# A change to a kernel

A Trainium2 kernel in raw Bass. Each change is traced through the code before it is run; then its result is given, and at the end why.

## The inputs

The reference program's inputs, by name, type and shape:

~~~text
x: float32 [8, 256, 128]
ctx_1024: float32 [8, 256, 128]
L0_attn_W_dkv: float32 [128, 32]
L0_attn_W_uk: float32 [32, 512]
L0_attn_W_uv: float32 [32, 512]
L0_attn_W_dq: float32 [128, 64]
L0_attn_W_uq: float32 [64, 512]
L0_attn_W_qr: float32 [64, 256]
L0_attn_W_kr: float32 [128, 32]
L0_attn_W_out: float32 [512, 128]
L0_attn_idx_wq: float32 [128, 256]
L0_attn_idx_wk: float32 [128, 64]
L0_attn_idx_w: float32 [4]
L0_attn_raw_delta: float32 [16]
L0_ffn_gate_w: float32 [8, 128]
L0_ffn_w1: float32 [8, 128, 512]
L0_ffn_b1: float32 [8, 512]
L0_ffn_w2: float32 [8, 512, 128]
L0_ffn_b2: float32 [8, 128]
~~~

## The kernel

This version passes the check below. Parts that the changes do not touch are left out, as marked.

~~~python
from contextlib import ExitStack
import numpy as np
import concourse.bass as bass
from concourse import mybir
from concourse.mybir import EngineType
ALU = mybir.AluOpType
ACT = mybir.ActivationFunctionType
F32 = mybir.dt.float32
BF16 = mybir.dt.bfloat16
U32 = mybir.dt.uint32
F32R = mybir.dt.float32r
I32 = mybir.dt.int32
AX = mybir.AxisListType.X
NB, L, DM = 8, 256, 128
NH, CKV, DR, DH, CQ = 8, 32, 32, 64, 64
WIN, FAR = 64, 32
NIH = 4
# ... lines 18 to 53 left out
def plan():
    at, free = {}, [(step, s) for step in range(2, NB) for s in TILE_SLOTS] + [(NB, s) for s in END_SLOTS]
# ... lines 56 to 61 left out
    gather, first, second, third = {}, {}, {}, {}
    for n in range(SORTED):
        g = GROUP_OF[n]
        if g < LAST:
            step, s = ends[g]
            s += 2 + 2 * (n - GROUPS[g][0][0])
            for table, late in ((gather, 0), (first, SUM_LATE), (second, MEAN_LATE), (third, NORM_LATE)):
                table[step + (s + late) // NS, (s + late) % NS] = n
    return at, gather, first, second, third
TILE_AT, GATHER_AT, SUM_AT, MEAN_AT, NORM_AT = plan()
ALONE = min(k for (step, _), (g, k) in TILE_AT.items() if g == LAST and step == NB)
def constants():
# ... lines 74 to 77 left out
    def cut(t, n):
        s = np.arange(n)[None, :]
        return np.where(s <= t - WIN, 3e38, np.where(s > t, -1e30 * (1 + s / 256.0), -3e38))
    c["cut_a"] = cut(64 + p[:, None], 128)
    c["cut_b"] = cut(192 + p[:64, None], 192)
# ... lines 83 to 88 left out
    two = lambda a, b: np.stack([a, b], 3).reshape(128, -1)
    co, si = np.cos(ang) * fac, np.sin(ang) * fac
    c["cos2"], c["sin2"] = two(co, co), two(si, si)
    c["ssin2"], c["scos2"] = two(-si, si), two(-co, co)
# ... lines 93 to 128 left out
class Sig:
    def __init__(self, sem, per, lead=0):
        self.sem, self.per, self.lead = sem, per, lead
    def at(self, n, k):
        return (n + self.lead) * self.per + k
class Own:
    def __init__(self, eng, sig):
        self.eng, self.sig, self.n, self.k = eng, sig, 0, 0
    def batch(self, s, n):
        self.n = n
        if s < 0:
            assert self.k in (0, self.sig.per), (self.sig.sem.name, self.k, self.sig.per)
            self.k = 0
    def did(self, ins):
        ins.then_inc(self.sig.sem, 1)
        self.k += 1
        return self.k
    def wait(self, k):
        self.eng.wait_ge(self.sig.sem, self.sig.at(self.n, k))
# ... lines 148 to 150 left out
class Inst:
    def __init__(self, n, par, half):
        self.n, self.par, self.half = n, par, half
        self.first, self.last = (isinstance(n, int) and n == k for k in (0, NB - 1))
# ... lines 155 to 158 left out
C_BY = "".join(by for _, by in C_USES)
def build(nc, io, out):
    ctx = ExitStack()
    with ctx:
        sb = lambda name, shape, dt=F32: ctx.enter_context(nc.sbuf_tensor(name, shape, dt))
        pb = lambda name: ctx.enter_context(nc.psum_tensor(name, [128, 512], F32))
        def sig(name, per, lead=0):
            return Sig(ctx.enter_context(nc.semaphore(name)), per, lead)
        con = constants()
        cat, parts = {}, []
        at = 0
# ... lines 170 to 180 left out
        C = lambda name, rows=128: cst[0:rows, cat[name][0]:cat[name][1]]
# ... lines 182 to 192 left out
        idxw = sb("idxw", [128, NIH])
# ... lines 194 to 206 left out
        ra, rb = sb("ra", [128, NIH, 128]), sb("rb", [64, NIH, 192])
        sa, sbb = sb("sa", [128, 128]), sb("sbb", [64, 192])
# ... lines 209 to 213 left out
        g1, g2 = sb("g1", [128, 256]), sb("g2", [128, 256])
# ... lines 215 to 225 left out
        rot_t = g1[:, 0:192]
# ... lines 227 to 251 left out
        before, ones = sb("before", [128, 128], BF16), sb("ones", [128, 128], BF16)
# ... lines 253 to 262 left out
        wt, ht = sb("wt", [128, NW, WB]), sb("ht", [128, 2, 4, 128])
        hs = qall[:, 0, :].rearrange("p (u f c) -> p u f c", u=2, f=4)
        accd, gg = [xr[:, n % 2, :, :] for n in DENSE], sb("gg", [128, len(DENSE), 2, NE])
        ot, gb = sb("ot", [128, NO, DM]), sb("gb", [128, NG, 4, DM])
        fst, fmv, fln = sb("fst", [128, 2, 6]), sb("fmv", [128, 2, 2]), sb("fln", [128, 6, 2])
        bG, bS = pb("bG"), pb("bS")
        bM = pb("bM")
        TURNED, LATENT, WEIGHED = 0, 256, 384
        bW = [pb("bW0"), pb("bW1")]
        bC = pb("bC")
        bH = pb("bH")
        bR = pb("bR")
        d_weights, d_out_weights, d_delta, d_late, d_tables = (
            sig(n, 0) for n in ("d_weights", "d_out_weights", "d_delta", "d_late", "d_tables"))
        d_x = [sig(f"d_x{i}", 16) for i in range(2)]
        d_cx = [sig(f"d_cx{i}", 32) for i in range(2)]
        d_put = [sig(f"d_put{i}", 32, 1) for i in range(2)]
        d_ck = sig("d_ck", 16 * len(WINDOWS))
        d_lat = [sig(f"d_lat{i}", 96) for i in range(2)]
        d_idx = [sig(f"d_idx{i}", 16) for i in range(2)]
        d_out = [sig(f"d_out{i}", 16, 1) for i in range(2)]
        w_full, w_free = sig("w_full", 7), sig("w_free", 7)
        s_prep = sig("s_prep", 14)
        s_rot, s_sin, s_dl = (sig(n, 1) for n in ("s_rot", "s_sin", "s_dl"))
        s_zero = sig("s_zero", 1)
        s_pass = sig("s_pass", 0)
        a_full = sig("a_full", 15, 2)
# ... lines 290 to 296 stand in the diff
        own_ga = sig("own_ga", 24, 1)
        g_kv, g_q = sig("g_kv", 1, 1), sig("g_q", 2, 1)
        g_spl, g_top = sig("g_spl", 5, 1), sig("g_top", 1, 1)
        o_ready = sig("o_ready", 6, 2)
        g_full = sig("g_full", 12, 2)
        g_out = sig("g_out", 12, 1)
        s_full = sig("s_full", 16, 1)
        s_max = sig("s_max", 16, 1)
        s_exp = sig("s_exp", 16, 1)
        s_rec = sig("s_rec", 16, 1)
        s_nrm = sig("s_nrm", 16, 1)
        m_full = sig("m_full", 17, 2)
        m_out = sig("m_out", 17, 1)
        c_full = sig("c_full", len(C_USES), 2)
        c_freeA = sig("c_freeA", C_BY.count("A"), 1)
        c_freeV = sig("c_freeV", C_BY.count("V"), 1)
        r_ks, r_qs = sig("r_ks", 2, 1), sig("r_qs", 2, 1)
        r_k, r_q = sig("r_k", 1, 1), sig("r_q", 1, 1)
        ln_st, ln_rs, ln_root = (sig(n, 2, 1) for n in ("ln_st", "ln_rs", "ln_root"))
        own_vc = sig("own_vc", 14, 1)
        own_ac = sig("own_ac", 2, 1)
        own_gc = sig("own_gc", 4, 1)
        r_v = sig("r_v", 4, 1)
        c_x1, c_x2 = sig("c_x1", 1, 1), sig("c_x2", 1, 1)
        c_av = sig("c_av", 2, 2)
        c_ret = sig("c_ret", 2, 1)
# ... lines 323 to 349 left out
        def program(stage_a, stage_b, stage_c, stage_d, tile_list, fetch, tile, collect, summed, means, normed, dense_first, dense_second, dense_end):
# ... lines 351 to 370 left out
            for step in range(-2, NB + 1):
                def batch(k):
                    n = step + k
                    return Inst(n, n % 2, n // 2) if 0 <= n < NB else None
                for s in range(NS):
                    def run(f, at_, k, lead, low=0):
                        for own, i in ((at_ + lead, batch(k)), (at_ + lead - NS, batch(k + 1))):
                            if i is not None and own >= low:
# ... lines 379 to 381 left out
                    def part(q):
                        if (step, s) in TILE_AT:
                            tile(*TILE_AT[step, s], q)
                    if step == 0 and s == 1:
                        for own in (1, 1.5):
                            stage_a(own, batch(1))
# ... lines 388 to 392 left out
                    part(0)
# ... lines 394 to 399 left out
                    part(1)
                    if step == 0 and s == 0:
                        for own in (-1, 0):
                            stage_a(own, batch(1))
# ... lines 404 to 432 left out
        def _(sp):
            for s_ in d_put + d_out:
                sp.sem_inc(s_.sem, s_.per * s_.lead)
            def load(group, count, pairs):
                for dst, src in pairs:
                    sp.dma_start(dst, src).then_inc(group.sem, 16)
                assert 16 * len(pairs) == count
            at_ = cat["ident"]
            raw = io["raw_delta"].rearrange("(o n) -> o n", o=1)
            load(d_delta, DELTA, (
                (dl[:, 0, 0:16], raw.broadcast_to([128, 16])),
                (dl[:, 0, 16:17], raw.rearrange("o (n k) -> o n k", k=1).broadcast_to([8, 16, 1])),
# ... lines 445 to 457 left out
            load(d_tables, TABLES, (
                (cst[:, at_[1]:], con_dram[:, at_[1]:]),
                (idxw[:, :], io["idx_w"].rearrange("(o n) -> o n", o=1).broadcast_to([128, NIH])),
            ))
            def stage_a(s, i):
# ... lines 463 to 466 left out
                if s == 13:
                    row = slots_dram[i.par]
                    put = row[0:128 * FAR].rearrange("(p j) -> p j", j=FAR)
                    sp.wait_ge(a_slot.sem, a_slot.at(i.n, 2))
# ... lines 471 to 473 left out
                if s == 17:
                    row = slots_dram[i.par]
                    sp.wait_ge(d_put[i.par].sem, d_put[i.par].at(i.half, 32))
                    sp.wait_ge(o_ready.sem, o_ready.at(i.n - 1, 6))
                    sp.dma_start(sidx[:, :], row.rearrange("(o n) -> o n", o=1).broadcast_to([128, (L - WIN) * FAR])).then_inc(d_idx[i.par].sem, 16)
                if s == 17:
                    sp.wait_ge(a_free.sem, a_free.at(i.n, 10))
# ... lines 481 to 483 left out
            def stage_b(s, i):
# ... lines 485 to 488 left out
                if s == int(s) + 0.25 and T0 <= int(s) + 1 < NT:
                    g = int(s) + 1 - T0
                    sp.wait_ge(g_out.sem, g_out.at(i.n, g + 1))
# ... lines 492 to 558 left out
            def normed(n):
                sp.wait_ge(f_ln.sem, f_ln.at(n, 2))
                sp.dma_start(out[n].rearrange("(t p) d -> p t d", p=128), acc[:, n % 2, :, :]).then_inc(d_out[n % 2].sem, 16)
            def dense_first(v):
                if 0 < v and v + NW - 1 < UNITS:
                    load_expert(v + NW - 1)
            def dense_second(v):
                pass
            def dense_end(d):
                n = DENSE[d]
                sp.wait_ge(e_ln.sem, e_ln.at(d, 2))
                sp.dma_start(out[n].rearrange("(t p) d -> p t d", p=128), accd[d][:, :, :]).then_inc(d_out[n % 2].sem, 16)
            program(stage_a, stage_b, stage_c, stage_d, tile_list, fetch, tile, collect, summed, means, normed, dense_first, dense_second, dense_end)
            for s_ in d_out:
                sp.wait_ge(s_.sem, s_.at(NB // 2 - 1, 16))
        @block.gpsimd
        def _(pool):
            for s_ in (own_ga, g_kv, g_q, g_spl, own_gc, r_k, r_q, r_v):
                pool.sem_inc(s_.sem, s_.per * s_.lead)
            nc.gpsimd.memset(kdn[:, :, 32:96], 0.0).then_inc(s_zero.sem, 1)
            nc.gpsimd.memset(cnm[:, :, :, :], 0.0).then_inc(s_zero.sem, 1)
            nc.gpsimd.memset(high[:, :], 0xFFFFF000).then_inc(s_zero.sem, 1)
            nc.gpsimd.memset(zt, 0.0).then_inc(s_zero.sem, 1)
            pool.wait_ge(s_zero.sem, 4)
            pool.wait_ge(s_rot.sem, 1)
            TT = nc.gpsimd.tensor_tensor
# ... lines 585 to 592 stand in the diff
                    pool.wait_ge(g_spl.sem, g_spl.at(i.n - 1, 5))
                    a = oa.did(TT(ktab[:, :, 32:64], kr[:, :, :], ka[:, :, :], ALU.add))
                    b = oa.did(TT(ktab[:, :, 64:80], kr[:, :, 16:32], ka[:, :, 16:32], ALU.add))
                    b = oa.did(TT(ktab[:, :, 80:96], kr[:, :, 0:16], ka[:, :, 0:16], ALU.add))
                    c = oa.did(nc.gpsimd.tensor_copy(kdn[:, :, 0:32], ktab[:, :, 0:32]))
                    oa.wait(b)
                    d = oa.did(TT(kg1[:, :, :], ktab[:, :, 32:64], rot_c[:, 2, :, :], ALU.mult))
                    e = oa.did(TT(kg2[:, :, :], ktab[:, :, 64:96], rot_s[:, 2, :, :], ALU.mult))
                    oa.wait(e)
                    TT(kdn[:, :, 96:128], kg1[:, :, :], kg2[:, :, :], ALU.add).then_inc(g_kv.sem, 1)
                if s in (7, 9):
                    t = (s - 7) // 2
                    if i.first and t == 1:
                        oa.wait(oa.k)
                        pool.wait_ge(g_q.sem, g_q.at(i.n, 1))
                        pool.wait_ge(v_q.sem, 1)
                        pool.sem_inc(own_ga.sem, 9)
                        oa.k += 9
                        pool.sem_inc(g_q.sem, 1)
                        return
                    pool.wait_ge(a_soft.sem, a_soft.at(i.n, t + 1))
                    pool.wait_ge(a_full.sem, a_full.at(i.n, 0))
                    a = oa.did(TT(pr[:, t, :], pr[:, t, :], pa[:, t, :], ALU.add))
                    oa.wait(a)
                    n4 = hv(pr[:, t, :])
                    pool.wait_ge(g_q.sem, g_q.at(i.n, t))
                    for kind in range(2):
# ... lines 620 to 623 left out
                        a = oa.did(TT(hv(g1[:, :]), n4, c4, ALU.mult))
                        for h in range(2):
                            b = oa.did(TT(hv(g2[:, :])[:, :, h, :], n4[:, :, 1 - h, :], s4[:, :, h, :], ALU.mult))
                        oa.wait(b)
                        u, v = (g[:, :].rearrange("p (h d) -> p h d", d=32) for g in (g1, g2))
                        if kind == 0:
                            oa.did(TT(qn[:, t, :, 32:64], u, v, ALU.add))
                            oa.did(TT(qn[:, t, :, 64:96], u, v, ALU.add))
                        else:
                            TT(qn[:, t, :, 96:128], u, v, ALU.add).then_inc(g_q.sem, 1)
                if s == 11:
# ... lines 635 to 637 left out
                    pool.wait_ge(g_top.sem, g_top.at(i.n, 1))
                    TT(krest[:, :], table, ktop[:, :], ALU.subtract).then_inc(g_spl.sem, 1)
                    pool.wait_ge(g_spl.sem, g_spl.at(i.n, 1))
                    two = lambda ap: ap.rearrange("p (t c) -> p t c", t=2)
# ... lines 642 to 644 left out
                    nc.gpsimd.tensor_copy(kstk[0:64, i.par, :, :], two(ktop[0:64, :])).then_inc(g_spl.sem, 1)
                    pool.wait_ge(g_spl.sem, g_spl.at(i.n, 4))
                    nc.gpsimd.tensor_copy(kstk[64:128, i.par, :, :], two(krest[0:64, :])).then_inc(g_spl.sem, 1)
# ... lines 648 to 650 left out
            def rotate(dst, src, cos, sin, t1, t2, done):
                cs, sn = (C(n).rearrange("p (t c) -> p t c", t=2) for n in (cos, sin))
                pairs = lambda ap: ap.rearrange("p t (c e) -> p t c e", e=2)
                oc.did(TT(t1[:, :, :], src, cs, ALU.mult))
                oc_last = None
                TT(pairs(t2[:, :, :])[:, :, :, 0], pairs(src)[:, :, :, 1], pairs(sn)[:, :, :, 0], ALU.mult)
                oc_last = oc.did(TT(pairs(t2[:, :, :])[:, :, :, 1], pairs(src)[:, :, :, 0], pairs(sn)[:, :, :, 1], ALU.mult))
                oc.wait(oc_last)
                TT(dst, t1[:, :, :], t2[:, :, :], ALU.add).then_inc(done.sem, 1)
            def stage_c(s, i):
                oc.batch(-1 if s < FIRST_C else 0, i.n)
# ... lines 662 to 666 left out
                if s == 0:
                    pool.wait_ge(c_av.sem, c_av.at(i.n - 1, 2))
                    pool.sem_inc(s_pass.sem, 1)
# ... lines 670 to 707 left out
            os_ = Own(pool, own_gf)
            def summed(n):
# ... lines 710 to 712 left out
                os_.batch(-1, n)
# ... lines 714 to 717 left out
                os_.wait(os_.did(TT(a, rows[:, 0, :, :], rows[:, 1, :, :], ALU.add)))
                TT(a, a, x2[:, n, :, :], ALU.add).then_inc(f_sum.sem, 1)
# ... lines 720 to 734 left out
            assert (oa.k, oc.k) == (own_ga.per, own_gc.per), ("own_ga", oa.k, own_ga.per)
        @block.tensor
        def _(pe):
            for s_ in (a_full, g_full, s_full, m_full, c_full, c_av, r_full):
                pe.sem_inc(s_.sem, s_.per * s_.lead)
            MM = nc.tensor.matmul
            ident = C("ident")
            def flip(dst, src, n, lo=0):
                return MM(dst, src, ident[lo:lo + n, lo:lo + n], is_transpose=True, start=True, stop=True)
# ... lines 744 to 785 left out
            def stage_a(s, i):
                p = i.par
                def bank(u):
                    if u >= 2:
                        pe.wait_ge(a_free.sem, a_free.at(i.n, u - 1))
                    else:
                        pe.wait_ge(a_free.sem, a_free.at(i.n - 1, 14 + u))
                    return bW[(u + p) % 2]
                full = lambda ins: ins.then_inc(a_full.sem, 1)
                if s == 0:
# ... lines 796 to 800 left out
                    if i.first:
                        absorb()
                if s == 1:
                    w = bank(1)
                    if i.first:
                        pe.wait_ge(d_late.sem, LATE)
                    pe.wait_ge(a_free.sem, a_free.at(i.n, 1))
# ... lines 808 to 811 left out
                if s == 1.5:
                    w = bank(2)
                    full(MM(w[:, 0:192], iwk[:, :], xT[:, 0:192], start=True, stop=True))
                    if i.first:
                        query_weights()
                if s == 3:
                    pe.wait_ge(a_free.sem, a_free.at(i.n, 3))
# ... lines 819 to 835 left out
                if s in (5, 5.5):
                    if i.first:
# ... lines 838 to 841 left out
                if s == 6:
# ... lines 843 to 846 left out
                    if i.first:
# ... lines 848 to 862 left out
            def gather(i, tile):
                p, g = i.par, tile - T0
                if tile % 2 == 0:
                    pe.wait_ge(o_ready.sem, o_ready.at(i.n, g // 2 + 1))
                if g == 0:
                    pe.wait_ge(g_spl.sem, g_spl.at(i.n, 5))
                pe.wait_ge(g_out.sem, g_out.at(i.n, g))
# ... lines 870 to 873 left out
                else:
                    products = [(kspl[:, p, part, :], 0) for part in range(2)]
# ... lines 876 to 881 left out
            def scores(i, tile):
                p, g = i.par, tile - T0
                if tile == 0 or tile > T0:
                    pe.wait_ge(s_max.sem, s_max.at(i.n, tile))
# ... lines 886 to 894 left out
                pe.wait_ge(g_out.sem, g_out.at(i.n, g + 1))
# ... lines 896 to 903 left out
            def turn(i, tile):
                pe.wait_ge(s_nrm.sem, s_nrm.at(i.n, tile + 1))
# ... lines 906 to 924 left out
            def stage_b(s, i):
                if s < 0:
                    return
                if s == 0:
                    pe.wait_ge(a_free.sem, a_free.at(i.n, 15))
# ... lines 930 to 938 left out
                if 1 <= s <= NT + 1:
                    pe.wait_ge(m_out.sem, m_out.at(i.n, s - 1))
                    pe.sem_inc(s_pass.sem, 1)
# ... lines 942 to 950 left out
            def stage_c(s, i):
                p = i.par
                def emptied(use, n=i.n):
                    u = C_AT[use]
                    f = c_freeA if C_BY[u] == "A" else c_freeV
# ... lines 956 to 969 left out
                if s in (-2, -1.5):
                    t = int(2 * s + 4)
                    if i.first and t == 0:
                        pe.wait_ge(w_free.sem, 7)
                    w = bank(f"keys{t}")
                    pe.wait_ge(r_ks.sem, r_ks.at(i.n, 2))
# ... lines 976 to 1000 left out
                if s in (4.5, 9):
                    t = s // 9
                    w = bank(f"queries{int(t)}")
                    pe.wait_ge(r_qs.sem, r_qs.at(i.n, 2))
# ... lines 1005 to 1024 left out
            def stage_d(s, i):
# ... lines 1026 to 1032 left out
                if s == 2 and i.n in DENSE:
                    pe.sem_inc(r_full.sem, 1)
# ... lines 1035 to 1055 left out
            def first(g, k):
# ... lines 1057 to 1081 left out
            def tile(g, k, q):
                n = GROUPS[g][1]
                if not alone(g, k):
# ... lines 1085 to 1088 left out
                    if q == 1 and 0 <= k + 1 < n:
                        first(g, k + 1)
                else:
                    if q == 0 and 0 <= k + 1 < n:
                        first(g, k + 1)
# ... lines 1094 to 1135 left out
        def _(act):
            for s_ in (a_free, a_soft, own_aa, s_exp, m_out, c_freeA, c_ret, ln_rs, own_ac, r_ex, own_ad, f_rs):
                act.sem_inc(s_.sem, s_.per * s_.lead)
# ... lines 1139 to 1146 left out
            def empty(k, pairs):
                act.wait_ge(w_full.sem, k)
                for dst, src in pairs:
                    last = copy(dst, src)
# ... lines 1151 to 1156 left out
                heads = absq[:, :].rearrange("q (c j n) -> q j c n", j=2, n=CKV)
                for j in range(2):
                    last = AC(heads[:, j, :, :], (bM, bC)[j][0:CQ, 0:128].rearrange("q (c n) -> q c n", c=4), ACT.Copy,
                              scale=SCALE)
                last.then_inc(w_free.sem, 1)
            oa = Own(act, own_aa)
            oc = Own(act, own_ac)
            def stage_a(s, i):
                p = i.par
                full = lambda u: act.wait_ge(a_full.sem, a_full.at(i.n, u + 1))
                free = lambda ins: ins.then_inc(a_free.sem, 1)
                ring = lambda u: bW[(u + p) % 2]
                oa.batch(s, i.n)
                if s == 0:
                    full(0)
                    free(copy(xT[:, :], ring(0)[:, 0:256]))
                    if i.first:
                        absorbed()
                if s == 1:
                    full(1)
                    free(copy(qiT[:, :, :], ring(1)[:, 0:384].rearrange("p (c n) -> p c n", c=2)))
                if s == 1.5:
                    full(2)
                    free(copy(kiT[:, :], ring(2)[:, 0:192]))
                    if i.first:
                        empty(5, [(wq_all[:, :], bG[:, :])])
                if s == 3:
# ... lines 1184 to 1190 stand in the diff
                        full(5 + r)
                        free(AC(rb[:, r::2, :], ring(5 + r)[0:64, 0:384].rearrange("p (c n) -> p c n", c=2), ACT.Relu))
                if s in (5, 5.5):
                    for t in [int(2 * s) - 10]:
                        full(7 + t)
                        w = ring(7 + t)
                        act.wait_ge(g_q.sem, g_q.at(i.n - 1, t + 1))
                        act.wait_ge(a_full.sem, a_full.at(i.n, 0))
                        copy(qn[:, t, :, 0:32], w[:, 0:256].rearrange("p (h c) -> p h c", c=32))
                        k = oa.did(AC(pa[:, t, :], w[:, 256:512], ACT.Abs))
                        free(AC(pr[:, t, :], w[:, 256:512], ACT.Relu))
                        oa.wait(k)
                        k = oa.did(AC(pa[:, t, :], pa[:, t, :], ACT.Exp, scale=-1.0))
                        oa.wait(k)
                        AC(pa[:, t, :], pa[:, t, :], ACT.Ln, bias=1.0).then_inc(a_soft.sem, 1)
                if s == 6:
                    full(9)
                    w = ring(9)
                    kv = w[:, 0:128].rearrange("p (t c) -> p t c", t=2)
                    act.wait_ge(g_spl.sem, g_spl.at(i.n, 0))
                    if not i.first:
                        act.wait_ge(d_ck.sem, d_ck.at(i.n - 1, 16 * len(WINDOWS)))
                    copy(ktab[:, :, 0:32], kv[:, :, 0:32])
                    k = oa.did(AC(ka[:, :, :], kv[:, :, 32:64], ACT.Abs))
                    free(AC(kr[:, :, :], kv[:, :, 32:64], ACT.Relu))
                    oa.wait(k)
# ... lines 1217 to 1219 left out
                if s == 7 and i.first:
# ... lines 1221 to 1223 left out
                if s == 9:
                    full(10)
                    copy(kd[:, p, :], ring(10)[:, 0:256]).then_inc(a_free.sem, 1)
                if s in (12, 12.5, 14, 14.5):
                    t = (int(s) - 12) // 2
                    for hg in [int(2 * s) % 2]:
                        u = 11 + 2 * t + hg
                        full(u)
                        dst = qall[:, p, 1024 * t:1024 * t + 1024].rearrange("p (t h) -> p h t", h=NH)[:, 4 * hg:4 * hg + 4, :]
                        free(copy(dst, ring(u)[:, :].rearrange("p (h t) -> p h t", h=4)))
            def stage_b(s, i):
# ... lines 1235 to 1237 left out
                if s == int(s):
                    if s < NT:
                        act.wait_ge(s_max.sem, s_max.at(i.n, s + 1))
                        act.wait_ge(s_nrm.sem, s_nrm.at(i.n, s - 1))
# ... lines 1242 to 1263 left out
            def rsqrt_start(i, k):
                act.wait_ge(ln_st.sem, ln_st.at(i.n, k))
                m = oc.did(AC(lnv[:, 1, :], lnv[:, 0, :], ACT.Ln))
                oc.wait(m)
                AC(lnv[:, 2, :], lnv[:, 1, :], ACT.Exp, scale=-0.5).then_inc(ln_rs.sem, 1)
            def stage_c(s, i):
                full = lambda use: act.wait_ge(c_full.sem, c_full.at(i.n, C_AT[use] + 1))
                free = lambda ins: ins.then_inc(c_freeA.sem, 1)
                oc.batch(-1 if s < FIRST_C else 0, i.n)
# ... lines 1273 to 1286 left out
                if s in (4.5, 9):
                    full("queries0" if s == 4.5 else "queries1")
                    for v in range(4):
                        last = AC(qV[:, :, v, :], bC[:, :].rearrange("p (g c) -> p g c", g=4), ACT.Copy,
                                  scale=C("variant")[:, v:v + 1])
# ... lines 1292 to 1298 left out
            od = Own(act, own_ad)
# ... lines 1300 to 1319 left out
                pass
            def summed(n):
                pass
            def means(n):
                act.wait_ge(f_st.sem, f_st.at(n, 1))
                od.batch(-1, n)
                od.wait(od.did(AC(fln[:, 1, :], fln[:, 0, :], ACT.Ln)))
                AC(fln[:, 2, :], fln[:, 1, :], ACT.Exp, scale=-0.5).then_inc(f_rs.sem, 1)
            def normed(n):
                pass
            def dense_first(v):
                if v >= 2:
                    act.wait_ge(e_second.sem, e_second.at(v - 2, 1))
                t = TILES + v
                for half in range(2):
                    act.wait_ge(e_first.sem, e_first.at(v, half + 1))
                    w = (bH, bG)[half]
                    for f in range(2):
                        b = FF + 2 * half + f
                        last = AC(hs[:, v % 2, 2 * half + f, :], w[:, 256 * f:256 * f + 256], ACT.Relu, bias=wt[:, t % NW, b:b + 1])
                    last.then_inc(e_h.sem, 1)
            def dense_second(v):
                pass
            def dense_end(d):
                means(DENSE[d])
            program(stage_a, stage_b, stage_c, stage_d, tile_list, fetch, tile, collect, summed, means, normed, dense_first, dense_second, dense_end)
# ... lines 1346 to 1352 stand in the diff
            prep = Own(dve, s_prep)
            def link(ins):
                prep.wait(prep.did(ins))
            dve.wait_ge(s_zero.sem, 4)
            nc.vector.memset(rank_t[0:32, :], 1.0)
            dve.wait_ge(s_sin.sem, 1)
            link(TS(dl[:, 2, :], dl[:, 1, :], 1.0, None, ALU.add))
            link(nc.vector.reciprocal(dl[:, 1, :], dl[:, 2, :]))
            link(TS(dl[:, 2, :], dl[:, 1, :], -2 * np.pi, np.pi, ALU.mult, ALU.add))
            link(TS(dl[:, 2, :], dl[:, 2, :], 3.1415925, -3.1415925, ALU.min, ALU.max))
            TS(dl[:, 3, :], dl[:, 1, :], -np.pi, None, ALU.mult).then_inc(s_dl.sem, 1)
            dve.wait_ge(s_sin.sem, 3)
            link(TT(dl[:, 1, :], dl[:, 5, :], dl[:, 5, :], ALU.mult))
            link(TS(dl[:, 0, :], dl[:, 1, :], -2.0, 1.0, ALU.mult, ALU.add))
            link(TS(dl[:, 1, :], dl[:, 4, :], -1.0, None, ALU.mult))
            wide = lambda ap: ap.rearrange("p (g d) -> p g d", d=16)
            cd, sd = (dl[:, k:k + 1, 0:16].broadcast_to([128, 12, 16]) for k in (0, 1))
            rc, rs = (r[:, :, :, :].rearrange("p k t (h d) -> p (k t h) d", d=16) for r in (rot_c, rot_s))
            rt = wide(rot_t[:, :])
            dve.wait_ge(d_tables.sem, TABLES)
            link(TT(rc, wide(C("cos2")), cd, ALU.mult))
            link(TT(rt, wide(C("sin2")), sd, ALU.mult))
            link(TT(rc, rc, rt, ALU.subtract))
            link(TT(rs, wide(C("ssin2")), cd, ALU.mult))
            link(TT(rt, wide(C("scos2")), sd, ALU.mult))
            TT(rs, rs, rt, ALU.add).then_inc(s_rot.sem, 1)
            dve.wait_ge(s_rot.sem, 1)
            dve.wait_ge(d_late.sem, LATE)
            def ranks():
                for lo in (32, 64):
                    r = slice(lo, lo + 32)
                    link(TS(rank_u[r, :], C("rank_a")[r, :], dl[r, 0, 16:17], None, ALU.mult))
                    last = STT(rank_t[r, :], C("rank_b")[r, :], dl[r, 1, 16:17], rank_u[r, :], ALU.mult, ALU.add)
# ... lines 1386 to 1388 left out
                nc.vector.tensor_copy(before[:, :], C("before"))
                dve.wait_ge(s_rot.sem, 2)
                assert prep.k == s_prep.per, prep.k
            def second_half():
                oq = Own(dve, own_vq)
                hv = lambda ap: ap.rearrange("p (h a d) -> p h a d", a=2, d=16)
                dve.wait_ge(a_soft.sem, a_soft.at(0, 2))
                oq.wait(oq.did(TT(pr[:, 1, :], pr[:, 1, :], pa[:, 1, :], ALU.add)))
                n4 = hv(pr[:, 1, :])
                one, two = (r[:, :, :].rearrange("p t d -> p (t d)") for r in (r1, r2))
                u, v = (r.rearrange("p (h d) -> p h d", d=32) for r in (one, two))
                for kind in range(2):
# ... lines 1401 to 1404 left out
                    oq.did(TT(hv(one), n4, c4, ALU.mult))
                    for h in range(2):
                        k = oq.did(TT(hv(two)[:, :, h, :], n4[:, :, 1 - h, :], s4[:, :, h, :], ALU.mult))
                    oq.wait(k)
                    if kind == 0:
                        oq.did(TT(qn[:, 1, :, 32:64], u, v, ALU.add))
                        oq.did(TT(qn[:, 1, :, 64:96], u, v, ALU.add))
                    else:
                        TT(qn[:, 1, :, 96:128], u, v, ALU.add).then_inc(v_q.sem, 1)
            def top_keys(i):
                dve.wait_ge(g_kv.sem, g_kv.at(i.n, 1))
                dve.wait_ge(g_spl.sem, g_spl.at(i.n - 1, 5))
                TT(ktop[:, :].bitcast(U32), ktab[:, :, :].rearrange("p t c -> p (t c)").bitcast(U32), high[:, 0:1].broadcast_to([128, 192]),
                   ALU.bitwise_and).then_inc(g_top.sem, 1)
            ov, oc = Own(dve, own_va), Own(dve, own_vc)
            def settled():
                dve.sem_inc(s_pass.sem, 1)
            flat = lambda ap: ap.rearrange("p t c -> p (t c)")
            twice = lambda x: x[:, :, :].rearrange("p t (g o d) -> p (t g) o d", g=4, o=1).broadcast_to([128, 8, 2, 32])
            def split(top, rest, x, done, first):
                mask = high[:, 0:1].rearrange("p (a b c) -> p a b c", a=1, b=1) if len(x.shape) == 4 else high[:, 0:1]
                TT(top.bitcast(U32), x.bitcast(U32), mask.broadcast_to(list(x.shape)), ALU.bitwise_and).then_inc(done.sem, 1)
                dve.wait_ge(done.sem, first)
                TT(rest, x, top, ALU.subtract).then_inc(done.sem, 1)
            def weighted(raw, dst, cut, n):
                k = ov.did(TS(dst, raw[:, 0, :], idxw[0:n, 0:1], None, ALU.mult))
                for h in range(1, NIH):
# ... lines 1432 to 1442 stand in the diff
                v8_, i8_ = v[:, 8 * r:8 * r + 8], idx[:, 8 * r:8 * r + 8]
                if what == 0:
                    ins = nc.vector.max(v8_, s_)
                elif what == 1:
                    ins = nc.vector.max_index(i8_, v8_, s_)
                else:
# ... lines 1449 to 1459 stand in the diff
                    top_keys(i)
                for d in range(2) if s == int(s) else ():
                    ka_, kb_ = 2 * (s - 5) + d, 2 * (s - 6) + d
                    if 0 <= ka_ < 11:
                        top(i, ka_, top_a, sa[:, :], va, ia)
                    if 0 <= kb_ < 11:
                        top(i, kb_, top_b, sbb[:, :], vb, ib)
                if s == 12:
                    dve.wait_ge(d_put[1 - i.par].sem, d_put[1 - i.par].at(i.half - 1 + i.par, 32))
                    dve.wait_ge(top_a.sem, top_a.at(i.n, 11))
                    nc.vector.tensor_copy(ja[:, :], ia[:, :]).then_inc(a_slot.sem, 1)
                    dve.wait_ge(top_b.sem, top_b.at(i.n, 11))
                    nc.vector.tensor_copy(jb[:, :], ib[:, :]).then_inc(a_slot.sem, 1)
                    if i.first:
                        second_half()
                        top_keys(i)
                        ranks()
            def stage_b(s, i):
                p = i.par
                if s < 0:
                    return
                if s in (1.25, 3.25, 5.25, 7.25, 9.25, 11.25):
                    s = int(s)
                    c = s // 2
                    if c == 0:
                        dve.wait_ge(d_idx[p].sem, d_idx[p].at(i.half, 16))
                    dve.wait_ge(g_full.sem, g_full.at(i.n, 2 * c - 2))
                    src = sidx[:, 2 * SLOTS * c:2 * SLOTS * (c + 1)]
                    keys = 1 if c == 1 else 0
                    last = TS(oh[:, c % 2, 0, :], src, C("key_no")[:, keys:keys + 1], None, ALU.is_equal)
                    if c >= 4:
                        last = TS(oh[:, c % 2, 1, :], src, C("key_no")[:, 2:3], None, ALU.is_equal)
                    last.then_inc(o_ready.sem, 1)
                    return
                if s == int(s) + 0.75 and s < NT:
# ... lines 1495 to 1497 left out
                    nc.vector.reciprocal(rls[:, t % 2:t % 2 + 1], lsum[:, t % 2:t % 2 + 1]).then_inc(s_rec.sem, 1)
                    dve.wait_ge(m_full.sem, m_full.at(i.n, max(0, t - 1)))
                    dve.wait_ge(s_rec.sem, s_rec.at(i.n, t + 1))
                    TS(ppn[:, t % 2, 0:w], pp[:, t % 2, 0:w], rls[:, t % 2:t % 2 + 1], None,
                       ALU.mult).then_inc(s_nrm.sem, 1)
                if s != int(s):
                    return
                if s < NT:
                    dve.wait_ge(s_full.sem, s_full.at(i.n, s + 1))
                    if s < T0:
                        nc.vector.tensor_reduce(nmx[:, s % 2:s % 2 + 1], bS[:, 0:96], AX, ALU.max,
                                                negate=True).then_inc(s_max.sem, 1)
                    else:
                        dve.wait_ge(s_nrm.sem, s_nrm.at(i.n, s - 1))
                        nc.vector.tensor_tensor_reduce(pp[:, s % 2, :], bS[:, 0:SW], C(f"hide{s % 2}"), -1.0, 3e38, ALU.add, ALU.min,
                                                       accum_out=nmx[:, s % 2:s % 2 + 1]).then_inc(s_max.sem, 1)
                if T0 <= s + 1 < NT:
# ... lines 1515 to 1518 left out
                    TT(gs[:, g % 2, :].rearrange("p (t j) -> p t j", j=FAR),
                       bG[0:96, :].rearrange("p (t j) -> p t j", j=FAR),
                       rank_t[:, :].rearrange("p (o j) -> p o j", o=1).broadcast_to([96, TQ, FAR]),
                       ALU.mult).then_inc(g_out.sem, 1)
            def moments(own, y, stats, m, ln, done):
# ... lines 1524 to 1530 left out
                TS(ln[:, 0, :], m[:, :, 1], EPS, None, ALU.add).then_inc(done.sem, 1)
            def root(own, ln, done):
                own.wait(own.did(STT(ln[:, 3, :], ln[:, 2, :], -0.5, ln[:, 0, :], ALU.mult, ALU.mult)))
                own.wait(own.did(TT(ln[:, 4, :], ln[:, 3, :], ln[:, 2, :], ALU.mult)))
                STT(ln[:, 5, :], ln[:, 4, :], 1.5, ln[:, 2, :], ALU.add, ALU.mult).then_inc(done.sem, 1)
# ... lines 1536 to 1540 left out
            def stage_c(s, i):
                p = i.par
                full = lambda use: dve.wait_ge(c_full.sem, c_full.at(i.n, C_AT[use] + 1))
                free = lambda ins: ins.then_inc(c_freeV.sem, 1)
                freed = lambda use: dve.wait_ge(c_freeV.sem, c_freeV.at(i.n, C_BY[:C_AT[use] + 1].count("V")))
                two = lambda ap: ap.rearrange("p (t c) -> p t c", t=2)
                oc.batch(-1 if s < FIRST_C else 0, i.n)
                if s == -2.5:
# ... lines 1549 to 1551 left out
                    split(parts[:, :, 0, :, :], parts[:, :, 1, :, :], twice(rkn), r_ks, r_ks.at(i.n, 1))
                if s == 0:
                    full("out")
                    dve.wait_ge(d_cx[p].sem, d_cx[p].at(i.half, 32))
                    free(TT(y[:, :, :], two(bC[:, 0:256]), xr[:, p, :, :], ALU.add))
                    freed("out")
                    moments(oc, y, bst, mv, lnv, ln_st)
                if s == 3:
# ... lines 1560 to 1562 left out
                    split(parts[:, :, 0, :, :], parts[:, :, 1, :, :], twice(rqn), r_qs, r_qs.at(i.n, 1))
                if s == 1:
                    dve.wait_ge(ln_rs.sem, ln_rs.at(i.n, 1))
                    normalise(oc, i, 1, x1, y, mv, lnv, c_x1)
                if s == -1:
                    full("state")
                    free(TT(st[:, :], bC[:, 0:128], C("carry"), ALU.mult))
                if s in SCORES_AT:
# ... lines 1571 to 1573 left out
                    free(TT(sm[:, u % 4, :].rearrange("p (v c) -> p v c", v=4), bC[:, :].rearrange("p (v c) -> p v c", v=4),
                            C("causal").rearrange("p (o c) -> p o c", o=1).broadcast_to([128, 4, 128]), ALU.mult))
                if s == 14.5:
                    full("retained")
                    dve.wait_ge(c_x1.sem, c_x1.at(i.n, 1))
                    free(TT(y[:, :, :], two(bC[:, 0:256]), x1[:, :, :], ALU.add))
                    freed("retained")
                    moments(oc, y, bst, mv, lnv, ln_st)
                if s == 15.5:
                    dve.wait_ge(ln_rs.sem, ln_rs.at(i.n, 2))
                    normalise(oc, i, 2, x2[:, i.n, :, :], y, mv, lnv, c_x2)
            od, of = Own(dve, own_vd), Own(dve, own_vf)
            def over_experts(r):
                return mx2[:, r, :].rearrange("p (t o) -> p t o", o=1).broadcast_to([128, 2, NE])
            def router(i):
                dve.wait_ge(r_ex.sem, r_ex.at(i.n, 1))
                k = od.did(nc.vector.tensor_reduce(mx2[:, 1, :], ex[:, :, :], AX, ALU.add))
# ... lines 1591 to 1605 left out
                if i.n in DENSE:
                    gates(i, k)
                    dve.sem_inc(own_vd.sem, own_vd.per - od.k)
                    od.k = own_vd.per
                    return
                for r in range(2):
                    k = od.did(TT(hm[:, i.par, r, :, :], C("expert_no").rearrange("p (o e) -> p o e", o=1).broadcast_to([128, 2, NE]),
                                  f8[:, :, r:r + 1].broadcast_to([128, 2, NE]), ALU.is_equal))
                od.wait(k)
                TT(hot[:, :, :], hm[:, i.par, 0, :, :], hm[:, i.par, 1, :, :], ALU.add).then_inc(r_m.sem, 1)
            oe = Own(dve, own_ve)
            def gates(i, k):
                for r in range(2):
                    k = oe.did(TT(hm[:, i.par, r, :, :], C("expert_no").rearrange("p (o e) -> p o e", o=1).broadcast_to([128, 2, NE]),
# ... lines 1620 to 1625 left out
                for t in range(2):
                    last = STT(gg[:, d, t, :], hm[:, i.par, 1, t, :], v8[:, i.n, t, 1:2], gg[:, d, t, :], ALU.mult, ALU.add)
                last.then_inc(r_gate.sem, 1)
            def stage_d(s, i):
                p = i.par
                od.batch(s, i.n)
# ... lines 1632 to 1638 left out
                if s == 3 and i.n not in DENSE:
                    dve.wait_ge(r_full.sem, r_full.at(i.n, 2))
                    since = C("nothing") if i.n == GROUPS[GROUP_OF[i.n]][0][0] else taken[:, :]
                    k = od.did(TT(place[:, p, :, :], bR[:, 16:32].rearrange("p (t e) -> p t e", t=2),
                                  since.rearrange("p (o e) -> p o e", o=1).broadcast_to([128, 2, NE]), ALU.add))
                    od.wait(k)
                    TT(taken[:, :], bR[:, 32:40], since, ALU.add).then_inc(r_place.sem, 1)
            ol, os_ = Own(dve, own_vl), Own(dve, own_vs)
            def tile_list(g):
                ol.batch(-1, g)
# ... lines 1649 to 1652 left out
                k = ol.did(TT(each(flag[:, 0:n]), taken[:, :].rearrange("p (e o) -> p e o", o=1).broadcast_to([128, NE, n // NE]),
                              each(C(f"row_start{len(batches)}")), ALU.is_gt))
                ol.wait(k)
                k = ol.did(nc.vector.tensor_tensor_scan(upto[:, 0:n], flag[:, 0:n], flag[:, 0:n], 0.0, ALU.add, ALU.max))
# ... lines 1657 to 1660 left out
                for b in batches:
                    os_.batch(-1, b)
                    base = row0[:, :].rearrange("p (o e) -> p o e", o=1).broadcast_to([128, 2, NE])
                    k = os_.did(TT(place[:, b % 2, :, :], place[:, b % 2, :, :], base, ALU.add))
# ... lines 1665 to 1669 left out
                    k = os_.did(nc.vector.tensor_reduce(qs[:, :], qq[:, :, :], AX, ALU.add))
# ... lines 1671 to 1674 left out
                k = ol.did(TT(past[:, :, :], ends_row.broadcast_to([1, MOST, NE]),
                              C("tile_row", 1).rearrange("p (t e) -> p t e", e=NE), ALU.is_le))
                ol.wait(k)
                k = ol.did(nc.vector.tensor_reduce(owner[:, :], past[:, :, :], AX, ALU.add))
# ... lines 1679 to 1682 left out
            def tile(g, k, q):
# ... lines 1684 to 1690 left out
                if q == 1 and 0 <= k < n:
# ... lines 1692 to 1695 left out
                    TT(ot[:, t % NO, :], second_bank(g, k)[:, 0:128], wt[:, t % NW, B2_AT:], ALU.add).then_inc(t_out.sem, 1)
# ... lines 1697 to 1705 left out
            def summed_rows(n, rows):
                of.batch(-1, n)
# ... lines 1708 to 1711 left out
            def dense_first(v):
                d, e, t = v // NE, v % NE, TILES + v
                if e == 0:
                    dve.wait_ge(r_gate.sem, r_gate.at(d, 1))
                dve.wait_ge(d_wt[t % NW].sem, d_wt[t % NW].at(t // NW, 16))
                for r in range(2):
                    before_ = x2[:, DENSE[d], r, :] if e == 0 else accd[d][:, r, :]
                    k = oe.did(STT(accd[d][:, r, :], wt[:, t % NW, B2_AT:], gg[:, d, r, e:e + 1], before_, ALU.mult, ALU.add))
                oe.wait(k)
            def dense_second(v):
                d, e = v // NE, v % NE
                dve.wait_ge(e_second.sem, e_second.at(v, 1))
                for r in range(2):
                    k = oe.did(STT(accd[d][:, r, :], bW[v % 2][:, 128 * r:128 * r + 128], gg[:, d, r, e:e + 1], accd[d][:, r, :],
                                   ALU.mult, ALU.add))
                oe.wait(k)
                dve.sem_inc(e_out.sem, 1)
            def dense_end(d):
                n = DENSE[d]
                if d == 0:
                    dve.wait_ge(f_ln.sem, f_ln.at(SORTED - 1, 2))
                else:
                    dve.wait_ge(e_ln.sem, e_ln.at(d - 1, 2))
                summed_rows(n, accd[d])
                dve.wait_ge(f_rs.sem, f_rs.at(n, 1))
                root(of, fln, f_root)
                dve.wait_ge(f_root.sem, f_root.at(n, 1))
# ... lines 1739 to 1745 stand in the diff
    "W_dkv", "W_uk", "W_uv", "W_dq", "W_uq", "W_qr", "W_kr", "W_out", "idx_wq", "idx_wk", "idx_w", "raw_delta",
)] + ["L0_ffn_gate_w"]
def kernel(**inputs):
    import concourse.bacc as bacc
    from concourse.bass_utils import run_bass_kernel_spmd
    nc = bacc.Bacc("TRN2", target_bir_lowering=False, num_devices=1)
    arrays, io = {}, {}
    for name in _INS:
        a = np.ascontiguousarray(inputs[name])
        arrays["in_" + name] = a
        short = name.replace("L0_attn_", "").replace("L0_ffn_", "").replace("ctx_1024", "ctx")
        io[short] = nc.dram_tensor("in_" + name, a.shape, mybir.dt.from_np(a.dtype), kind="ExternalInput").ap()
    w1, w2, b1, b2 = (np.asarray(inputs["L0_ffn_" + n]) for n in ("w1", "w2", "b1", "b2"))
    packed = np.ascontiguousarray(np.concatenate([
        w1, b1.reshape(NE, 4, 128).transpose(0, 2, 1),
        w2.reshape(NE, 4, 128, DM).transpose(0, 2, 1, 3).reshape(NE, 128, 4 * DM),
        np.broadcast_to(b2[:, None, :], (NE, 128, DM))], axis=2))
    arrays["in_experts"] = packed
    io["experts"] = nc.dram_tensor("in_experts", packed.shape, F32, kind="ExternalInput").ap()
    out = nc.dram_tensor("out", (NB, L, DM), F32, kind="ExternalOutput").ap()
    build(nc, io, out)
    r = run_bass_kernel_spmd(nc, [arrays], core_ids=[0])
    return r.results[0]["out"]
~~~

## The check

Each version is built for the chip and then run in the instruction-level simulator with its race detector on. The run must end, and the outputs must be finite and agree with the reference within bounds. A version can fail by a data race, a semaphore race, a deadlock, NaN or inf, wrong values, a read of memory that it has not written, or a refusal by the build. The simulator fills memory that was never written with NaN and refuses most reads of bytes that still belong to an earlier tile. The race detector takes semaphore waits and drains, with what follows from them, as order. Queue order serves between TensorE's matmuls and transposes, except in the row-tile case below; on another engine it does not order a compute instruction's write after an earlier compute instruction's read, whatever the distance. It also counts as data races, when nothing orders them, two engines on one PSUM bank and 32-partition quadrant, reads included; two matmuls from different row tiles of one tiling mode into one bank and quadrant; and two Pool instructions in which different Q7 cores both read or both write the same 16 partitions, the cores being counted from each operand's start partition. A wait on an engine's compute instruction covers its earlier compute instructions. Most reads of SBUF or PSUM bytes last written under another tensor's name are refused, padding included.

## Change 1, to the kernel above

~~~diff
--- before.py
+++ after.py
@@ -290,7 +290,7 @@
         a_free = sig("a_free", 15, 2)
         own_aa = sig("own_aa", 6, 1)
         a_soft = sig("a_soft", 3, 1)
-        own_va = sig("own_va", 10, 1)
+        own_va, own_gw, a_sum = sig("own_va", 0), sig("own_gw", 14), sig("a_sum", 2, 1)
         own_vq, v_q = sig("own_vq", 8), sig("v_q", 1)
         top_a, top_b = sig("top_a", 11, 1), sig("top_b", 11, 1)
         a_slot = sig("a_slot", 2, 1)
@@ -585,8 +585,28 @@
             oa = Own(pool, own_ga)
             oc = Own(pool, own_gc)
             hv = lambda ap: ap.rearrange("p (h a d) -> p h a d", a=2, d=16)
+            ow = Own(pool, own_gw)
+            def weighted(raw, dst, cut, n, one, two):
+                k = ow.did(nc.gpsimd.tensor_scalar(dst, raw[:, 0, :], idxw[0:n, 0:1], None, ALU.mult))
+                for h in range(1, NIH):
+                    part = (one, two)[h % 2]
+                    m = ow.did(nc.gpsimd.tensor_scalar(part, raw[:, h, :], idxw[0:n, h:h + 1], None, ALU.mult))
+                    ow.wait(m)
+                    k = ow.did(TT(dst, dst, part, ALU.add))
+                ow.wait(k)
+                TT(dst, dst, cut, ALU.min).then_inc(a_sum.sem, 1)
             def stage_a(s, i):
                 oa.batch(s, i.n)
+                if s < 0 and not i.first:
+                    ow.batch(s, i.n - 1)
+                if s == 4 and not i.first:
+                    pool.wait_ge(a_free.sem, a_free.at(i.n, 5))
+                    pool.wait_ge(top_a.sem, top_a.at(i.n - 1, 11))
+                    weighted(ra, sa[:, :], C("cut_a"), 128, g1[:, 0:128], g2[:, 0:128])
+                if s == 5 and not i.first:
+                    pool.wait_ge(a_free.sem, a_free.at(i.n, 7))
+                    pool.wait_ge(top_b.sem, top_b.at(i.n - 1, 11))
+                    weighted(rb, sbb[:, :], C("cut_b", 64), 64, g1[0:64, 0:192], g2[0:64, 0:192])
                 if s == 6:
                     pool.wait_ge(a_soft.sem, a_soft.at(i.n, 3))
                     pool.wait_ge(a_full.sem, a_full.at(i.n - 1, 11))
@@ -1184,7 +1204,7 @@
                     for r in range(2):
                         full(3 + r)
                         if r == 0:
-                            act.wait_ge(own_va.sem, own_va.at(i.n, 0))
+                            act.wait_ge(a_sum.sem, a_sum.at(i.n, 0))
                         free(AC(ra[:, r::2, :], ring(3 + r)[:, 0:256].rearrange("p (c n) -> p c n", c=2), ACT.Relu))
                 if s == 4.5:
                     for r in range(2):
@@ -1346,7 +1366,7 @@
             assert oa.k == own_aa.per and oc.k == own_ac.per, (oa.k, oc.k)
         @block.vector
         def _(dve):
-            for s_ in (own_va, g_top, r_ks, r_qs, top_a, top_b, a_slot, o_ready, g_out, s_max, s_rec, s_nrm, c_freeV, ln_st, own_vc,
+            for s_ in (a_sum, g_top, r_ks, r_qs, top_a, top_b, a_slot, o_ready, g_out, s_max, s_rec, s_nrm, c_freeV, ln_st, own_vc,
                        c_x1, c_x2, r_lg, r_m, r_place, own_vd, own_vf, f_st, ln_root):
                 dve.sem_inc(s_.sem, s_.per * s_.lead)
             TT, TS, STT = nc.vector.tensor_tensor, nc.vector.tensor_scalar, nc.vector.scalar_tensor_tensor
@@ -1432,11 +1452,11 @@
                     ov.wait(k)
                     k = ov.did(STT(dst, raw[:, h, :], idxw[0:n, h:h + 1], dst, ALU.mult, ALU.add))
                 ov.wait(k)
-                ov.did(TT(dst, dst, cut, ALU.min))
+                TT(dst, dst, cut, ALU.min).then_inc(a_sum.sem, 1)
             def top(i, k, sig_, s_, v, idx):
                 r, what = k // 3, k % 3
                 if k == 0:
-                    dve.wait_ge(own_va.sem, own_va.at(i.n, 5 if sig_ is top_a else 10))
+                    dve.wait_ge(a_sum.sem, a_sum.at(i.n, 1 if sig_ is top_a else 2))
                 else:
                     dve.wait_ge(sig_.sem, sig_.at(i.n, k))
                 settled()
@@ -1449,11 +1469,10 @@
                     ins = nc.vector.match_replace(s_, v8_, s_, TAKEN)
                 ins.then_inc(sig_.sem, 1)
             def stage_a(s, i):
-                ov.batch(s, i.n)
-                if s == 4:
+                if s == 4 and i.first:
                     dve.wait_ge(a_free.sem, a_free.at(i.n, 5))
                     weighted(ra, sa[:, :], C("cut_a"), 128)
-                if s == 5:
+                if s == 5 and i.first:
                     dve.wait_ge(a_free.sem, a_free.at(i.n, 7))
                     weighted(rb, sbb[:, :], C("cut_b", 64), 64)
                 if s == 9 and not i.first:
@@ -1739,7 +1758,7 @@
                 for r in range(2):
                     TS(accd[d][:, r, :], accd[d][:, r, :], fmv[:, r, 0:1], fln[:, 5, r:r + 1], ALU.subtract, ALU.mult).then_inc(e_ln.sem, 1)
             program(stage_a, stage_b, stage_c, stage_d, tile_list, fetch, tile, collect, summed, means, normed, dense_first, dense_second, dense_end)
-            assert ov.k == own_va.per and oc.k == own_vc.per, (ov.k, oc.k)
+            assert oc.k == own_vc.per, oc.k
 WEIGHTS, OUT_WEIGHTS, DELTA, LATE, TABLES = 16 * 6, 16 * 2, 16 * 2, 16 * 5, 16 * 2
 CLEARED = 16 * sum((n + 3) // 4 for _, n in GROUPS)
 _INS = ["x", "ctx_1024"] + ["L0_attn_" + n for n in (
~~~

### Trace

1. The diff, hunk by hunk.
- Signals: `own_va` goes from per 10, lead 1 to per 0, lead 0. New are `own_gw` (14, lead 0) and `a_sum` (2, lead 1).
- Pool: a new `weighted` reads `ra`/`rb`, `idxw` and the cuts, writes `sa`/`sbb`, and uses `g1`/`g2` as scratch. It runs at s 4 and 5 for every batch but the first.
- ACT s 3: the guard on `ra` moves from `own_va` to `a_sum`.
- DVE prologue: `a_sum` replaces `own_va` in the lead increments.
- DVE `weighted`/`top`: the last min increments `a_sum`, and `top` waits for 1 or 2 of it.
- DVE stage_a: `ov.batch` goes, and `weighted` runs for `i.first` only.
- DVE end: the `ov.k` assert goes.

2. DVE's own count with per 0. `at(n,k)` is (0+0)*0+k = k. One `weighted` gives 1+3 = 4 marks, so the two calls in batch 0 wait for at most 4 and then 8, cumulatively. `ov.k` is never reset and `own_va` starts at 0, so value and target agree. Per*lead was the only pre-increment, and it is now 0.

3. Pool's own count. One call gives k=1, then for h=1,2,3 a product and an add, ending at 7. Two calls give 14 = `own_gw` per. `ow.batch(s, i.n - 1)` makes batch 1 n=0 (targets 1..14), batch 4 n=3 (43..56) and batch 7 n=6 (85..98). Does the reset come once the previous batch is finished, and at all? The printed default `low=0` raises doubt, and lines 379 to 381 are left out. But `oa.batch` on the same lines resets only for s<0 and asserts k is 0 or 24. Its waits use (n+1)*24+k, so the passing kernel must have had an s<0 call per batch, after the s 9 work of the batch before. Batch 1 has the printed call with own=-1. The s 4 and 5 calls precede s 9, so k is 14 there.

4. `a_sum` values. The lead gives 2. DVE's batch 0 gives 3 and 4; Pool's batch n gives 2n+3 and 2n+4. `top` waits for at(n,1)=2n+3 and at(n,2)=2n+4; ACT waits for at(n,0)=2n+2, which is both sums of n-1. At n=7 the values are 17 and 18, and ACT waits for 16.

5. Can Pool's increments meet a wait intended for DVE's? Pool's first increment, to 5, follows `a_free.at(1,5)`. That comes from ACT after its wait for `a_sum.at(1,0)`=4, so both DVE increments have landed. Within a batch Pool's two increments come from one engine, with `ow.wait` between them covering the first min. The semaphore has two incrementing engines but a single order of values.

6. `ra`/`rb` as inputs. a_free numbering: xT 1, qiT 2, kiT 3, the two `ra` halves 4 and 5, the two `rb` halves 6 and 7. Pool waits for 5 before `ra` and 7 before `rb`. In the other direction, ACT overwrites `ra` of n+1 after 2(n+2), that is after Pool's `rb` min of n, and a wait on that instruction covers Pool's earlier reads. The `rb` write at 4.5 comes later on ACT than that wait, so it is covered too.

7. `sa`/`sbb`. Pool writes `sa` after `top_a.at(n-1,11)`. `top` issues k 0..10, eleven increments, the last reading `sa`; DVE's `match_replace` writes are earlier. `sbb` has `top_b` likewise. DVE reads the new `sa` after 2n+3 and `sbb` after 2n+4. In `stage_a`, `ka_` is 0 at s=5 and `kb_` is 0 at s=6, one slot after Pool's 4 and 5.

8. Inside Pool's `weighted`. h=1 writes `two` (g2), and the wait for m also covers the first write of `dst`; then `dst` is updated. h=2 writes `one` (g1); its m comes after the h=1 add, so that wait covers the add. h=3 rewrites g2, whose reader was the h=1 add, already covered. `ow.wait(k)` precedes the min. The Trainium skill (GPSIMD Engine Reference) warns that consecutive Pool instructions are no barrier between the Q7 cores; here every operand starts at partition 0, and the dependencies have waits anyway.

9. `g1`/`g2` against Pool's rotations, the riskiest sharing. In batch n-1 the last reader is `TT(qn[:, t, :, 96:128], u, v, ALU.add)` at s 9, marked only on `g_q`. Is a wait on it, or on something later, passed before s 4 of batch n? At s 11 the `krest` subtraction increments `g_spl`, and `pool.wait_ge(g_spl.sem, g_spl.at(i.n, 1))` follows. It waits on a later Pool instruction, so it covers the reader. In batch 0 the t=1 pass returns early and t=0 is covered by the same line. In the other direction, at s 7 g1 and g2 are written again; the h=2 and h=3 adds were covered by the m wait of h=3 and by `ow.wait(k)`. `rot_t` aliases g1 on DVE, but Pool waits for `s_rot` 1 at its start, after the table chain's last use of it. Any use of g1 in the left-out lines is not visible.

10. New reads on Pool. `idxw` arrives under `d_tables`; DVE waits for it before the `s_rot` increment that Pool awaits. The cuts are also ordered through `top_a`/`top_b` of batch 0, which follow DVE's reads of them.

11. Legality. All operands are SBUF fp32, with a [P,1] scalar of equal rows. [128,128] matches `g1[:, 0:128]`, and [64,192] matches `g1[0:64, 0:192]`. No PSUM is involved. A separate product and add replaces the multiply-add; at most roundings differ. No new tensor takes space; two semaphores are added.

12. Waits lost on DVE. For n≥1 the own waits at s 4 and 5 vanish, and they might have covered write-after-read elsewhere on DVE. The removed `a_free` waits return through `a_sum`. No printed pair depends on the missing ones.

13. Deadlock. Pool s 4 needs ACT s 3 and the previous batch's `top_a`; Pool s 5 needs ACT 4.5; DVE 5 and 6 need Pool 4 and 5. All point back in program order. Forward waits are Pool's s 9 of batch 0 on `v_q` and its s 11 on `g_top`, both set by DVE at s 12. Of the sums, DVE needs only its own batch 0 ones to get there, which `i.first` keeps on DVE, and its other waits on the way point back, so no cycle closes.

14. Weighing. No fault is found. The riskiest new access is Pool's write of `g1`/`g2` after the previous batch's rotation reads them, closed by the `g_spl.at(i.n, 1)` wait at s 11. The second is the two-engine `a_sum`, closed by ACT's wait. What remains open is left-out uses of `own_va`, g1 or g2. The forecast is a pass.

Verdict before the run: it passes the check (chance of passing: 84 in 100).

### Result

The version was refused by the build.

~~~text
AssertionError: tensor_tensor on nc.gpsimd: min with in0 dt.float32, in1 dt.float32 and out dt.float32 has no Pool-engine datapath: with a floating-point out the Pool engine runs only pow, or add, subtract and mult on floating-point inputs (neuron-cc: NCC_IBIR766 "the Pool engine only supports pow/add/subtract/mult for float TensorTensor", or NCC_IXCG966 / NCC_IXCG083 when in0 is a 32- or 64-bit integer); use nc.vector.tensor_tensor
  line 389, in program: run(stage_a, s, 1, LEAD_A)
  line 381, in run: f(own, i)
  line 605, in stage_a: weighted(ra, sa[:, :], C("cut_a"), 128, g1[:, 0:128], g2[:, 0:128])
  line 597, in weighted: TT(dst, dst, cut, ALU.min).then_inc(a_sum.sem, 1)
~~~

## Trying a fix

The build refuses `TT(dst, dst, cut, ALU.min)` at line 597, reached from the `sa` call at line 605: with a float output, Pool's `tensor_tensor` runs only pow, add, subtract and mult. The change's new Pool `weighted` set this off by copying the minimum over from DVE. Step 11 of the trace checked shapes and memory but not the operation. The `sbb` call shares that body, so it has the same slip. The products and adds may stay on Pool, seven marks a call. A repair must run both minima on DVE, behind Pool's last add and before the first `max`. `top` at `k == 0` is the place: it waits for `own_gw` 7 or 14 of `i.n - 1`, clips, and keeps the `a_sum` increments for ACT. Batch 0 already clips on DVE.

~~~diff
--- before.py
+++ after.py
@@ -587,5 +587,5 @@
             hv = lambda ap: ap.rearrange("p (h a d) -> p h a d", a=2, d=16)
             ow = Own(pool, own_gw)
-            def weighted(raw, dst, cut, n, one, two):
+            def weighted(raw, dst, n, one, two):
                 k = ow.did(nc.gpsimd.tensor_scalar(dst, raw[:, 0, :], idxw[0:n, 0:1], None, ALU.mult))
                 for h in range(1, NIH):
@@ -595,5 +595,4 @@
                     k = ow.did(TT(dst, dst, part, ALU.add))
                 ow.wait(k)
-                TT(dst, dst, cut, ALU.min).then_inc(a_sum.sem, 1)
             def stage_a(s, i):
                 oa.batch(s, i.n)
@@ -603,9 +602,9 @@
                     pool.wait_ge(a_free.sem, a_free.at(i.n, 5))
                     pool.wait_ge(top_a.sem, top_a.at(i.n - 1, 11))
-                    weighted(ra, sa[:, :], C("cut_a"), 128, g1[:, 0:128], g2[:, 0:128])
+                    weighted(ra, sa[:, :], 128, g1[:, 0:128], g2[:, 0:128])
                 if s == 5 and not i.first:
                     pool.wait_ge(a_free.sem, a_free.at(i.n, 7))
                     pool.wait_ge(top_b.sem, top_b.at(i.n - 1, 11))
-                    weighted(rb, sbb[:, :], C("cut_b", 64), 64, g1[0:64, 0:192], g2[0:64, 0:192])
+                    weighted(rb, sbb[:, :], 64, g1[0:64, 0:192], g2[0:64, 0:192])
                 if s == 6:
                     pool.wait_ge(a_soft.sem, a_soft.at(i.n, 3))
@@ -1457,4 +1456,7 @@
                 r, what = k // 3, k % 3
                 if k == 0:
+                    if not i.first:
+                        dve.wait_ge(own_gw.sem, own_gw.at(i.n - 1, 7 if sig_ is top_a else 14))
+                        TT(s_, s_, C("cut_a") if sig_ is top_a else C("cut_b", 64), ALU.min).then_inc(a_sum.sem, 1)
                     dve.wait_ge(a_sum.sem, a_sum.at(i.n, 1 if sig_ is top_a else 2))
                 else:
~~~

Pool keeps only mult and add, and all `a_sum` increments now come from DVE, in the order `sa`, `sbb`. Counts stay at 14 and 2 per batch. Pool's closing `ow.wait(k)` orders its next increment after the counted ones, and ACT's `a_sum` wait still covers Pool's reads of `ra` and `rb` through DVE's wait. DVE waits where it already did. What remains is a hidden fault in left-out uses of `g1` or `g2`, or in lost DVE coverage. Chance of passing: 82 in 100.

The patched version passed the check.

The run confirms that Pool's remaining products and adds build and that the new order holds in the simulator; the patched version was not run on a chip. It cures the fault, but both minima return to DVE, so that part of the move is given up. "A repair must run both minima on DVE" holds for a minimum kept as a `tensor_tensor`, which the message sends to `nc.vector.tensor_tensor`. The message does not fix the place on that engine: DVE's `stage_a`, just before the `top` loop, is another candidate.

## Why change 1 failed

The rule comes from the build's message: which engine a floating-point `tensor_tensor` may run on depends on its ALU operation, and min is outside Pool's short list. Before the change the same words, `TT(dst, dst, cut, ALU.min)`, stood in DVE's function, where `TT` is `nc.vector.tensor_tensor`. In Pool's function the name stands for `nc.gpsimd.tensor_tensor`, so the copied call changed engine without changing its text.

On a chip. The build refuses this version, so no program exists and nothing reaches a chip.

The trace in hindsight. Step 11 went wrong. It says "Legality. All operands are SBUF fp32, with a [P,1] scalar of equal rows", then checks shapes and the absence of PSUM. An operation moved between engines was taken as legal because its operands were.

The printed code pointed at the question. Every other Pool `TT` shown uses `ALU.add`, `ALU.mult` or `ALU.subtract`; the new `ALU.min` is the only other operation. The bit mask that starts the key split stays on DVE as `ALU.bitwise_and`, while its subtraction into `krest` runs on Pool. That pattern does not prove the rule, but it marks min as the risk to be weighed.

Step 8 passed over the same line, closing only its order: "`ow.wait(k)` precedes the min". Step 14 accordingly ranked `g1`/`g2` as the riskiest access, and its forecast of a pass was wrong. The patched version keeps that sharing and passed. The counts of steps 2 to 4 hold.

To carry over. When a floating-point `tensor_tensor` moves from VectorE to Pool, check the ALU operation itself as well as operand memory and shape: per the message only pow, add, subtract and mult build there, so a floating-point `tensor_tensor` min cannot make the move as it stands.
